# A change to a kernel

A Trainium2 kernel in raw Bass. Each change is traced through the code before it is run; then its result is given, and at the end why.

## The inputs

From the reference program:

~~~python
kernel_name = 'mk_flamingo_gated_d2_seqx_r4_fdd3f1'
~~~

The reference program's inputs, by name, type and shape:

~~~text
x: float32 [32, 128, 256]
ctx_1024: float32 [32, 128, 256]
mask_BxS2_ik0: int32 [32, 128]
g_xattn: float32 [2]
g_ffn: float32 [2]
L0_xattn_Wq: float32 [256, 256]
L0_xattn_bq: float32 [256]
L0_xattn_Wk: float32 [256, 256]
L0_xattn_bk: float32 [256]
L0_xattn_Wv: float32 [256, 256]
L0_xattn_bv: float32 [256]
L0_xattn_Wo: float32 [256, 256]
L0_xattn_bo: float32 [256]
L0_ffn_Wr: float32 [256, 8]
L0_ffn_br: float32 [8]
L0_ffn_W_up: float32 [4, 256, 682]
L0_ffn_b_up: float32 [4, 682]
L0_ffn_W_down: float32 [8, 682, 256]
L0_ffn_b_down: float32 [8, 256]
L1_xattn_w_sim: float32 [768]
L1_xattn_b_sim: float32 [1]
L1_xattn_W_qv: float32 [1024, 256]
L1_xattn_b_qv: float32 [256]
L1_ffn_wg: float32 [256, 8]
L1_ffn_W: float32 [8, 256, 256]
L1_ffn_b: float32 [8, 256]
~~~

## The kernel

This version passes the check below. Parts that the changes do not touch are left out, as marked.

~~~python
import numpy as np
import concourse.bass as bass
from concourse import mybir
from contextlib import ExitStack
F32 = mybir.dt.float32
BF16 = mybir.dt.bfloat16
I32 = mybir.dt.int32
ALU = mybir.AluOpType
ACT = mybir.ActivationFunctionType
AX = mybir.AxisListType
REDUCE_MAX = bass.bass_isa.ReduceOp.max
P = 128
BATCHES, SEQ, D = 32, 128, 256
TOKENS = BATCHES * SEQ
QUAD = 4
QT = QUAD * P
QUADS = TOKENS // QT
HALVES = D // P
HEADS, HD = 16, 16
EXPERTS = 8
CAP = TOKENS // EXPERTS
# ... lines 22 to 39 left out
def setup(nc, S, T):
    with ExitStack() as ctx:
        sem = ctx.enter_context(Semaphores(nc)).new
        mask_i = ctx.enter_context(nc.sbuf_tensor("mask_i", [BATCHES, SEQ], I32))
# ... lines 44 to 46 left out
        loaded, made, masked, stored, tanhed = (sem(n) for n in
# ... lines 48 to 60 left out
        def _(pool):
# ... lines 62 to 68 left out
            for m in (S["ident"], S["ident_b"]):
                nc.gpsimd.affine_select(out=m[:], in_=m[:], compare_op=ALU.not_equal, fill=1.0, base=0,
                                        pattern=[[-1, P]], channel_multiplier=1).then_inc(made, 1)
        @block.vector
        def _(dve):
            dve.wait_ge(loaded, 48)
            nc.vector.tensor_scalar(mask_add[:], mask_i[:], 0.0, MASKED, ALU.is_equal, ALU.mult).then_inc(masked, 1)
# ... lines 76 to 79 left out
def project_qkv(nc, S, T):
    with ExitStack() as ctx:
        sb = lambda n, s, d=F32: ctx.enter_context(nc.sbuf_tensor(n, s, d))
        sem = ctx.enter_context(Semaphores(nc)).new
# ... lines 84 to 101 left out
        weights = sem("pa_weights")
        x_in_s = [sem(f"pa_x{i}") for i in range(2)]
        c_in_s = [sem(f"pa_c{i}") for i in range(2)]
        stats_s, moments_s, rstd_s, xn_s = (sem(n) for n in ("pa_stats", "pa_moments", "pa_rstd", "pa_xn"))
        vareps_s = sem("pa_vareps")
        xt_ps, ct_ps, q_ps, k_ps, v_ps = (sem(n) for n in ("pa_xt_ps", "pa_ct_ps", "pa_q_ps", "pa_k_ps", "pa_v_ps"))
        xt_s, ct_s, hi_s, lo_s, v_s = (sem(n) for n in ("pa_xt", "pa_ct", "pa_hi", "pa_lo", "pa_v"))
        qk_out = [sem(f"pa_qk_out{i}") for i in range(2)]
        v_outs = [sem(f"pa_v_out{i}") for i in range(2)]
# ... lines 111 to 115 left out
        def _(sp):
            def load(q, par, first):
# ... lines 118 to 120 left out
                sp.dma_start(x_in[par][:], x_t[:, bass.ds(q * QUAD, QUAD), :]).then_inc(x_in_s[par], 16)
                sp.dma_start(c_in[par][:], c_t[:, bass.ds(q * QUAD, QUAD), :]).then_inc(c_in_s[par], 16)
            def store(q, par):
                sp.wait_ge(lo_s, 4 * q + 4)
                for j, name in enumerate(("qparts", "kparts")):
                    for h in range(HALVES):
                        sp.dma_start(T[name][:, h * P:(h + 1) * P, bass.ds(q * QT, QT)].rearrange("s p t -> p s t"),
                                     parts[par][:, j, h]).then_inc(qk_out[par], 16)
                sp.wait_ge(v_s, 2 * q + 2)
                sp.dma_start(v_t[:, bass.ds(q * QUAD, QUAD), :], v_out[par][:]).then_inc(v_outs[par], 16)
# ... lines 131 to 137 left out
            with sp.Fori(0, QUADS // 2 - 1) as pair:
# ... lines 139 to 147 left out
        def _(pool):
            with pool.Fori(0, QUADS) as q:
# ... lines 150 to 154 left out
        def _(dve):
# ... lines 156 to 163 left out
            def norm(q, par, first):
# ... lines 165 to 168 left out
                for t in range(QUAD):
                    ins = nc.vector.tensor_scalar(xn[par][:, t, :], x_in[par][:, t, :], moments[:, t, 0:1], rstd[:, t:t + 1],
                                                  ALU.subtract, ALU.mult)
                ins.then_inc(xn_s, 1)
            def quad(q, par, first, fresh, last=False):
# ... lines 174 to 178 left out
                if not last:
                    norm(q + 1, 1 - par, first)
                for h in range(HALVES):
                    dve.wait_ge(hi_s, 4 * q + (h + 1))
                    nc.vector.scalar_tensor_tensor(parts[par][:, 0, h, 1, :], ps_q[h][:], bias_qk[:, 0, h:h + 1],
                                                   parts[par][:, 0, h, 0, :], ALU.add, ALU.subtract).then_inc(lo_s, 1)
# ... lines 185 to 190 left out
                for h in range(HALVES):
                    dve.wait_ge(hi_s, 4 * q + (h + 3))
                    nc.vector.scalar_tensor_tensor(parts[par][:, 1, h, 1, :], ps_k[h][:], bias_qk[:, 1, h:h + 1],
                                                   parts[par][:, 1, h, 0, :], ALU.add, ALU.subtract).then_inc(lo_s, 1)
# ... lines 195 to 204 left out
            with dve.Fori(1, QUADS // 2 - 1) as pair:
# ... lines 206 to 209 left out
            quad(QUADS - 1, 1, False, False, last=True)
        @block.scalar
        def _(act):
            def quad(q, par, first):
# ... lines 214 to 218 left out
                for h in range(HALVES):
# ... lines 220 to 222 left out
                    nc.scalar.activation(parts[par][:, 0, h, 0, :], ps_q[h][:], ACT.Identity,
                                         bias=bias_qk[:, 0, h:h + 1]).then_inc(hi_s, 1)
                for h in range(HALVES):
                    act.wait_ge(k_ps, q + 1)
                    nc.scalar.activation(parts[par][:, 1, h, 0, :], ps_k[h][:], ACT.Identity,
                                         bias=bias_qk[:, 1, h:h + 1]).then_inc(hi_s, 1)
# ... lines 229 to 231 left out
            with act.Fori(1, QUADS // 2) as pair:
# ... lines 233 to 235 left out
        def _(pe):
# ... lines 237 to 274 left out
            with pe.Fori(1, QUADS // 2) as pair:
                for par in range(2):
                    quad(pair * 2 + par, par, pair * 16 + 16, False)
TILES = TOKENS // P
STACK = 3 * HD + 1
SLOTW = 32
class Step:
    def __init__(self, base, k):
        self.base, self.k = base, k
    def plus(self, d):
        return Step(self.base, self.k + d)
    def count(self, per, extra):
        return self.base * (4 * per) + (self.k * per + extra)
    def dma(self, slots, per=1):
        return self.base * (4 // slots * 16 * per) + 16 * per * (self.k // slots + 1)
    def exists(self):
        return not isinstance(self.base, int) or 0 <= self.base * 4 + self.k < TILES
    def tile(self):
        return self.base * 4 + self.k
# ... lines 294 to 296 left out
def steps(engine, emit, tail):
    for k in range(4):
        emit(Step(0, k))
    with engine.Fori(1, TILES // 4 - 1) as base:
        for k in range(4):
            emit(Step(base, k))
    for k in range(4 + tail):
        emit(Step(TILES // 4 - 1, k))
def attention(nc, S, T):
    ROWS, SHIFTED, HALF = 3 * HD + 1, 3 * HD + 3, 64
    PAIRS = HEADS // 2
    with ExitStack() as ctx:
        sb = lambda n, s, d=F32: ctx.enter_context(nc.sbuf_tensor(n, s, d))
        sem = ctx.enter_context(Semaphores(nc)).new
# ... lines 311 to 315 left out
        mask_i, masked = sb("b_mask_i", [BATCHES, P], I32), sb("b_masked", [BATCHES, P])
# ... lines 317 to 338 left out
        w_s, thbo_s, wide_s, mask_s, chain, key_ps, key_s = (sem("pb_" + n) for n in (
            "w", "thbo", "wide", "mask", "chain", "key_ps", "key"))
        ones_s = [sem(f"pb_ones{i}") for i in range(3)]
        q_in, k_in = [sem(f"pb_q{i}") for i in range(3)], [sem(f"pb_k{i}") for i in range(3)]
        nm_in, v_in_s, x_in_s = ([sem(f"pb_{n}{i}") for i in range(2)] for n in ("nm", "vin", "xin"))
        x1_out, xn_out = [sem(f"pb_x1out{i}") for i in range(2)], [sem(f"pb_xnout{i}") for i in range(2)]
        (s_ps, max_s, nm_hi_s, nm_s, nmT_ps, nmT_s, st_ps, exp_s, av_ps, ctxT_s, ctxT_ps, inv_s, attn_s, aT_ps, aT_s,
         o_ps, x1_s, stats_s, mom_s, ve_s, rstd_s, xn_s, xnT_ps, xnT_s, lg_ps, lg_s, vw_s, xb_s) = (
            sem("pb_" + n) for n in (
# ... lines 348 to 359 left out
        def rows_of(stack, t, h, n):
            base = h // PAIRS * HALF
            return stack[t // QUAD % 3][base:base + n, h % PAIRS, of_tile(t)]
        @block.sync
        def _(sp):
            def load_stacks(q, halves=(0, 1)):
# ... lines 366 to 368 left out
                for half in halves:
                    at = half * HALF
                    heads = lambda name, part: T[name][part, half * P:(half + 1) * P, toks].rearrange("(h r) t -> r h t", r=HD)
# ... lines 372 to 374 left out
                    for i, part in enumerate((0, 1, 0)):
                        sp.dma_start(ks[q % 3][at + i * HD:at + (i + 1) * HD, :, :], heads("kparts", part)).then_inc(k_in[q % 3], 16)
                    sp.dma_start(ks[q % 3][at + 3 * HD:at + ROWS, :, :], T["mask_row"][toks].unsqueeze(0).unsqueeze(0).broadcast_to(
# ... lines 378 to 426 left out
        def _(pool):
# ... lines 428 to 438 left out
            def split_max(t):
# ... lines 440 to 445 left out
                G.tensor_tensor(nm_parts[:, :, 1, :], both, nm_parts[:, :, 0, :], ALU.subtract).then_inc(nm_s, 1)
# ... lines 447 to 450 left out
            G.tensor_scalar(bo[:], bo[:], S["tanh_g"][:, 0:1], None, ALU.mult).then_inc(thbo_s, 1)
# ... lines 452 to 472 left out
        def _(dve):
            V = nc.vector
            def key_columns():
# ... lines 476 to 479 left out
                V.tensor_scalar(by_key[:, 0, :], masked[:], -1.0 / HD ** 0.5, 1.0 / HD ** 0.5, ALU.mult, ALU.add).then_inc(chain, 1)
                dve.wait_ge(chain, 2)
                V.tensor_scalar(floor[:], every[:], -MASKED, MASKED, ALU.mult, ALU.add).then_inc(chain, 1)
                dve.wait_ge(chain, 4)
                V.tensor_scalar(by_key[:, 1, :], masked[:], floor[:], None, ALU.mult).then_inc(chain, 1)
# ... lines 485 to 494 left out
            def normalise(t):
# ... lines 496 to 503 left out
                V.tensor_tensor(attn[:].rearrange("p (h d) -> p h d", h=HEADS), heads[:, :, 0:HD],
                                inv_sum[:].unsqueeze(2).broadcast_to([P, HEADS, HD]), ALU.mult).then_inc(attn_s, 1)
            def residual(t):
# ... lines 507 to 511 left out
                V.scalar_tensor_tensor(x1[t // 2 % 2][:, t % 2, :], ps_o, S["tanh_g"][:, 0:1], x_res[t // QUAD % 2][:, t % QUAD, :],
                                       ALU.mult, ALU.add).then_inc(x1_s, 1)
# ... lines 514 to 520 left out
            def norm(t):
# ... lines 522 to 525 left out
                V.tensor_scalar(xn[t // 2 % 2][:, t % 2, :], x1[t // 2 % 2][:, t % 2, :], moments[t % 2][:, 0:1], rstd[:],
                                ALU.subtract, ALU.mult).then_inc(xn_s, 1)
# ... lines 528 to 547 left out
        def _(act):
            A = nc.scalar
            ones = T["ones_row"][0:PAIRS * QT].rearrange("(a h t) -> a h t", a=1, h=PAIRS)
            for i in range(3):
                for half in range(2):
                    r = half * HALF + 3 * HD
                    act.dma_start(qs[i][r:r + 1, :, :], ones).then_inc(ones_s[i], 16)
                    act.dma_start(ks[i][r + 1:r + 3, :, :], ones.broadcast_to([2, PAIRS, QT])).then_inc(ones_s[i], 16)
# ... lines 556 to 561 left out
            def exponentials(t, u):
# ... lines 563 to 565 left out
                for b in range(2):
                    A.activation(probs[2 * u + b][:], ps_st[b][:].rearrange("p (h q) -> p h q", h=4), ACT.Exp,
                                 bias=key_cols[:, 1, t:t + 1], scale=key_cols[:, 0, t:t + 1]).then_inc(exp_s, 1)
# ... lines 569 to 685 left out
                if is_tile(s):
                    context(s, 1)
                t = s - 1
                if is_tile(t):
                    pe.wait_ge(attn_s, t + 1)
                    pe.wait_ge(nmT_s, min(t + 3, TILES))
                    for h in range(HALVES):
                        ins = M.transpose(ps_aT[:, h * P:(h + 1) * P], attn[:, h * P:(h + 1) * P], ident[:])
                    ins.then_inc(aT_ps, 1)
                t = s - 2
                if is_tile(t):
                    pe.wait_ge(xnT_s, t + 1)
                    pe.wait_ge(attn_s, min(t + 2, TILES))
                    for h in range(HALVES):
                        ins = M.matmul(ps_lg, xnT[:, h, :], wr[:, h, :], start=(h == 0), stop=(h == HALVES - 1))
                    ins.then_inc(lg_ps, 1)
# ... lines 702 to 708 stand in the diff
    nc.tensor.matmul(ps[:, 0:EXPERTS * TOK_T], tri[:], mask, start=True, stop=True)
    return nc.tensor.matmul(ps[:, EXPERTS * TOK_T:], ones[:], mask, start=True, stop=True)
def route_top_k(nc, S, T):
    E, TT, N = EXPERTS, TOK_T, EXPERTS * TOK_T
    with ExitStack() as ctx:
        sb = lambda n, s, d=F32: ctx.enter_context(nc.sbuf_tensor(n, s, d))
        sem = ctx.enter_context(Semaphores(nc)).new
        score = S["score"]
        s_et = score[:].rearrange("p t e -> p e t")
# ... lines 718 to 731 stand in the diff
        above, equal, chosen, early = (sb(n, [P, E, TT], BF16) for n in ("above", "equal", "chosen", "early"))
        scan = sb("scan", [P, E, TT])
        rank = sb("rank", [P, E, TT])
        n_above = sb("n_above", [P, E])
        pos_i, dig_i = sb("pos_i", [P, E, TT], I32), sb("dig_i", [P, 2, E, TT], I32)
        dig = sb("dig", [P, 2, E, TT], BF16)
        ramp_i, ramp = sb("ramp_i", [P, 32], I32), sb("ramp", [P, 32], BF16)
        tile_i, tile_no = sb("tile_i", [P, TT, 16], I32), sb("tile_no", [P, TT, 16], BF16)
        part_i, part_no = sb("part_i", [P, 1], I32), sb("part_no", [P, 1])
        hot_a = [sb(f"hot_a{i}", [P, TT, 32], BF16) for i in range(2)]
        hot_b = [sb(f"hot_b{i}", [P, TT, 16], BF16) for i in range(2)]
        hot_v = [sb(f"hot_v{i}", [P, TT, 2, 16], BF16) for i in range(2)]
        idx_b = sb("idx_b", [32, 4, E, 2, 4], BF16)
        idx_f = sb("idx_f", [P, E, 2, 4])
        spread = sb("spread", [32, 4, P], BF16)
# ... lines 747 to 759 stand in the diff
        def _(sp):
            sp.dma_start(T["slots"].rearrange("(t p) d -> p t d", p=P),
                         S["zero"][:].unsqueeze(1).broadcast_to([P, TOKENS // P, ROW1])).then_inc(cleared_s, 16)
            sp.wait_ge(sc_s, 1)
            sp.dma_start(T["rows0"].rearrange("(t p) d -> p t d", p=P)[:, :, D:ROW0], score[:]).then_inc(out_s, 16)
            sp.wait_ge(out_s, 16)
            sp.wait_ge(cleared_s, 16)
# ... lines 767 to 777 stand in the diff
            nc.gpsimd.memset(S["keep"][:], 1.0).then_inc(tab_s, 1)
            pool.wait_ge(tab_s, 3)
            nc.gpsimd.affine_select(out=S["before"][:], in_=S["before"][:], compare_op=ALU.is_gt, fill=0.0, base=0,
                                    pattern=[[1, P]], channel_multiplier=-1).then_inc(tab_s, 1)
            nc.gpsimd.affine_select(out=S["keep"][:], in_=S["keep"][:], compare_op=ALU.is_gt, fill=0.0, base=0,
                                    pattern=[[0, E], [1, TT]], channel_multiplier=0).then_inc(tab_s, 1)
            pool.wait_ge(sel_s, 1)
            nc.gpsimd.affine_select(out=spread[:], in_=spread[:], compare_op=ALU.not_equal, fill=1.0, base=0,
                                    pattern=[[-1, 4], [1, P]], channel_multiplier=-4).then_inc(sel_s, 1)
            for e in range(E):
                pool.wait_ge(hotb_s, e + 1)
                if e >= 2:
                    pool.wait_ge(idx_ps, e - 1)
                nc.gpsimd.tensor_tensor(hot_v[e % 2][:, :, 1, :], hot_b[e % 2][:], tile_no[:], ALU.mult).then_inc(hott_s, 1)
        @block.scalar
        def _(act):
            act.wait_ge(sub_s, 1)
# ... lines 795 to 801 stand in the diff
                    act.wait_ge(idx_ps, e - 1)
                nc.scalar.activation(hot_v[e % 2][:, :, 0, :], hot_b[e % 2][:], ACT.Copy, scale=part_no[:]).then_inc(hotv_s, 1)
# ... lines 804 to 819 stand in the diff
            V.tensor_tensor(ex[:], lg, tmax[:].unsqueeze(2).broadcast_to([P, TT, E]), ALU.subtract).then_inc(sub_s, 1)
            dve.wait_ge(ex_s, 1)
            V.tensor_reduce(tsum[:], ex[:], AX.X, ALU.add).then_inc(sum_s, 1)
            dve.wait_ge(sum_s, 1)
# ... lines 824 to 851 stand in the diff
            dve.wait_ge(thrb_s, 1)
            thr_et = thr_b[:].unsqueeze(2).broadcast_to([P, E, TT])
            V.tensor_tensor(above[:], s_et, thr_et, ALU.is_gt).then_inc(cmp_s, 1)
            V.tensor_tensor(equal[:], s_et, thr_et, ALU.is_equal).then_inc(cmp_s, 1)
            def ranks(ps_c, done):
                tot = ps_c[:, N:]
                V.tensor_tensor_scan(scan[:].rearrange("p e t -> p (e t)"), S["keep"][:].rearrange("p e t -> p (e t)"), tot, 0.0,
                                     ALU.mult, ALU.add).then_inc(scan_s, 1)
                dve.wait_ge(scan_s, done + 1)
                V.tensor_tensor(scan[:], scan[:], tot.rearrange("p (e t) -> p e t", e=E), ALU.subtract).then_inc(off_s, 1)
                dve.wait_ge(off_s, done + 1)
                V.tensor_tensor(rank[:], scan[:], ps_c[:, 0:N].rearrange("p (e t) -> p e t", e=E), ALU.add).then_inc(rank_s, 1)
                dve.wait_ge(rank_s, done + 1)
            dve.wait_ge(cnt1_s, 1)
            dve.wait_ge(tab_s, 5)
            V.tensor_reduce(n_above[:], ps_t[:, N:2 * N].rearrange("p (e t) -> p e t", e=E), AX.X, ALU.add).then_inc(red_s, 1)
            ranks(ps_c, 0)
            dve.wait_ge(red_s, 1)
            V.tensor_tensor(rank[:], rank[:], n_above[:].unsqueeze(2).broadcast_to([P, E, TT]), ALU.add).then_inc(early_s, 1)
            dve.wait_ge(early_s, 1)
            V.scalar_tensor_tensor(early[:].rearrange("p e t -> p (e t)"), rank[:].rearrange("p e t -> p (e t)"), CAP - 0.5,
                                   equal[:].rearrange("p e t -> p (e t)"), ALU.is_lt, ALU.mult).then_inc(mix_s, 1)
            dve.wait_ge(mix_s, 1)
            V.tensor_tensor(chosen[:], early[:], above[:], ALU.add).then_inc(ch_s, 1)
            dve.wait_ge(cnt2_s, 1)
            ranks(ps_i, 1)
            V.tensor_scalar(rank[:], rank[:], 2.0 * TOKENS, None, ALU.add).then_inc(pos_s, 1)
            dve.wait_ge(pos_s, 1)
            V.scalar_tensor_tensor(pos_i[:].rearrange("p e t -> p (e t)"), chosen[:].rearrange("p e t -> p (e t)"), -2.0 * TOKENS,
                                   rank[:].rearrange("p e t -> p (e t)"), ALU.mult, ALU.add).then_inc(posi_s, 1)
            dve.wait_ge(posi_s, 1)
            V.tensor_scalar(dig_i[:, 0], pos_i[:], 4, None, ALU.logical_shift_right).then_inc(dg_s, 1)
            V.tensor_scalar(dig_i[:, 1], pos_i[:], 15, None, ALU.bitwise_and).then_inc(dg_s, 1)
# ... lines 885 to 887 left out
            for e in range(E):
# ... lines 889 to 892 left out
                    dve.wait_ge(hotv_s, e - 1)
                V.tensor_tensor(hot_b[par][:], ramp[:, 0:16].unsqueeze(1).broadcast_to([P, TT, 16]),
                                dig[:, 1, e, :].unsqueeze(2).broadcast_to([P, TT, 16]), ALU.is_equal).then_inc(hotb_s, 1)
                V.tensor_tensor(hot_a[par][:], ramp[:].unsqueeze(1).broadcast_to([P, TT, 32]),
                                dig[:, 0, e, :].unsqueeze(2).broadcast_to([P, TT, 32]), ALU.is_equal).then_inc(hot_s, 1)
            dve.wait_ge(idx_ps, E)
            V.tensor_copy(idx_b[:].rearrange("a g e v c -> a e v g c"),
                          ps_n[0:32, 0:E * 32].rearrange("a (e v g c) -> a e v g c", e=E, v=2, g=4)).then_inc(idxf_s, 1)
            dve.wait_ge(spr_ps, 1)
            V.tensor_copy(idx_f[:], ps_c[:, 0:E * 8].rearrange("p (e v c) -> p e v c", e=E, v=2)).then_inc(idxi_s, 1)
            dve.wait_ge(idxi_s, 1)
            V.scalar_tensor_tensor(S["idx"][:], idx_f[:, :, 1, :], float(P), idx_f[:, :, 0, :], ALU.mult, ALU.add)
        @block.tensor
        def _(pe):
            pe.wait_ge(sc_s, 1)
            for j in range(2):
# ... lines 909 to 918 stand in the diff
            pe.wait_ge(tab_s, 5)
            pe.wait_ge(thrb_s, 1)
            flat = lambda m: m[:].rearrange("p e t -> p (e t)")
            nc.tensor.matmul(ps_t[:, N:2 * N], S["ones_b"][:], flat(above), start=True, stop=True)
            running_count(nc, flat(equal), S["before"], S["ones_b"], ps_c).then_inc(cnt1_s, 1)
            pe.wait_ge(ch_s, 1)
            running_count(nc, flat(chosen), S["before"], S["ones_b"], ps_i).then_inc(cnt2_s, 1)
            for e in range(E):
                pe.wait_ge(hot_s, e + 1)
                pe.wait_ge(hotv_s, e + 1)
                pe.wait_ge(hott_s, e + 1)
                for t in range(TT):
                    ins = nc.tensor.matmul(ps_n[0:32, e * 32:(e + 1) * 32], hot_a[e % 2][:, t, :],
                                           hot_v[e % 2][:, t].rearrange("p v b -> p (v b)"), start=(t == 0), stop=(t == TT - 1))
                ins.then_inc(idx_ps, 1)
            pe.wait_ge(idxf_s, 1)
# ... lines 935 to 939 left out
def expert_choice_ffn(nc, S, T):
    MT = -(-FFN // P)
    LAST = FFN - (MT - 1) * P
    ST = CAP // P
    with ExitStack() as ctx:
        sb = lambda n, s, d=F32: ctx.enter_context(nc.sbuf_tensor(n, s, d))
        two = lambda n, s, d=F32: [sb(f"{n}{i}", s, d) for i in range(2)]
        sem = ctx.enter_context(Semaphores(nc)).new
        ident = S["ident"]
        rows, gate = two("rows", [P, ST, ROW0]), two("gate", [P, ST])
        gT = two("gT", [P, HALVES, CAP])
        w_up, b_up, w_dn = two("w_up", [P, HALVES, FFN]), two("b_up", [P, MT]), two("w_dn", [P, MT, D])
        mid = [[sb(f"mid{i}_{m}", [P if m < MT - 1 else 64, CAP]) for m in range(MT)] for i in range(2)]
# ... lines 953 to 955 left out
        rows_in = [[sem(f"pd_rows{i}_{c}") for c in range(ST)] for i in range(2)]
        up_in, b_in, dn_in = ([sem(f"pd_{n}{i}") for i in range(2)] for n in ("up", "b_in", "dn"))
        added, one_s, t_ps, gT_s, gate_s, u_ps, mid_s, y_ps, y_s = (sem("pd_" + n) for n in (
# ... lines 959 to 990 left out
        def _(pool):
            def gather(e):
# ... lines 993 to 995 left out
                for c in range(ST):
                    pool.indirect_dma_start(
                        out=rows[e % 2][:, c, :], out_offset=None, in_=T["rows0"],
                        in_offset=bass.IndirectOffsetOnAxis(ap=S["idx"][:, e, c:c + 1], axis=0)).then_inc(rows_in[e % 2][c], 16)
            def add(e):
                for c in range(ST):
# ... lines 1002 to 1004 left out
                    pool.indirect_dma_start(
                        out=T["resid"], out_offset=bass.IndirectOffsetOnAxis(ap=S["idx"][:, e, c:c + 1], axis=0),
# ... lines 1007 to 1015 left out
        def _(dve):
            for i in range(2):
                nc.vector.memset(mid[i][MT - 1][:], 1.0).then_inc(one_s, 1)
            def prepare(e):
# ... lines 1020 to 1028 left out
                nc.vector.tensor_scalar(gate[i][:], rows[i][:, :, D + e], S["tanh_g"][:, 2:3], None, ALU.mult).then_inc(gate_s, 1)
            prepare(0)
            for e in range(EXPERTS):
# ... lines 1032 to 1034 left out
                for c in range(ST):
# ... lines 1036 to 1038 left out
                    nc.vector.tensor_scalar(y[e % 2][:, c, :], here(c), gate[e % 2][:, c:c + 1], None, ALU.mult).then_inc(y_s, 1)
        @block.scalar
        def _(act):
            act.wait_ge(one_s, 2)
            for e in range(EXPERTS):
# ... lines 1044 to 1049 left out
                for m in range(MT):
# ... lines 1051 to 1054 left out
                    nc.scalar.activation(mid[i][m][0:n, :], ps_u[k % 4][0:n, :], ACT.Silu, bias=b_up[e // 2 % 2][0:n, m:m + 1]).then_inc(mid_s, 1)
        @block.tensor
        def _(pe):
# ... lines 1058 to 1065 left out
            def up(e):
# ... lines 1067 to 1088 left out
            for e in range(EXPERTS):
                up(e)
# ... lines 1091 to 1094 left out
DROPPED = 2 * TOKENS
def deep_steps(engine, emit, head, tail):
    for k in range(-head, 8):
        emit(Step(0, k))
    with engine.Fori(2, TILES // 4 - 1) as base:
        for k in range(4):
            emit(Step(base, k))
    for k in range(4 + tail):
        emit(Step(TILES // 4 - 1, k))
def bidirectional_attention(nc, S, T):
    E = EXPERTS
    with ExitStack() as ctx:
        sb = lambda n, s, d=F32: ctx.enter_context(nc.sbuf_tensor(n, s, d))
        two = lambda n, s, d=F32: [sb(f"{n}{i}", s, d) for i in range(2)]
        sem = ctx.enter_context(Semaphores(nc)).new
# ... lines 1110 to 1140 left out
        rev_i, rev = sb("r_rev_i", [P, QUAD, E], I32), sb("r_rev", [P, QUAD, E])
        base_i, base = sb("r_base_i", [P, QUAD, E], I32), sb("r_base", [P, QUAD, E])
        tok_i = sb("r_tok_i", [P, TILES], I32)
# ... lines 1144 to 1146 left out
        rank, kept, place = sb("r_rank", [P, QUAD, E]), sb("r_kept", [P, QUAD, E]), sb("r_place", [P, QUAD, E])
        slot = sb("r_slot", [P, QUAD])
        dest = sb("r_dest", [P, TILES, 1], I32)
# ... lines 1150 to 1152 left out
        wf_s, w_s, thb_s, tab_s, mid_ps, mid_s = (sem("pe_" + n) for n in ("wf", "w", "thb", "tab", "mid_ps", "mid"))
        x_in_s, c_in_s = [sem(f"pe_xin{i}") for i in range(3)], [sem(f"pe_cin{i}") for i in range(3)]
        (st_s, mom_s, ve_s, rstd_s, shift_s, enc_s, prod_s, s1_s, te_ps, tc_ps, encT_s, cT_s, encW_s, sim_ps, max_s, exp_s, inv_s,
         an_s, at_ps, aT_s, v_s, vt_ps, vtop_s, vexp_s, vinv_s, vrow_s, batt_ps, batt_s, hc_ps, hcol_s, wc_s, hq_ps, hqT_s, ehqT_s,
         xb_s, out_ps, x3_s, st4_s, mom4_s, ve4_s, rstd4_s, x3_ps, x3T_s, lg_ps, lgs_s, stored_s) = (sem("pe_" + n) for n in (
# ... lines 1158 to 1160 left out
        sub_s, pexp_s, chosen_s, cnt_ps, counted_s, slot_s, dest_s, sent_s, chain, put_chain = (sem("pr_" + n) for n in (
# ... lines 1162 to 1169 left out
        over_d = lambda m: m.unsqueeze(1).broadcast_to([P, QUAD, D])
# ... lines 1171 to 1205 left out
        def _(pool):
            G = nc.gpsimd
            G.memset(ones[:], 1.0).then_inc(tab_s, 1)
            G.iota(rev_i[:], [[0, QUAD], [-1, E]], base=E, channel_multiplier=0).then_inc(tab_s, 1)
            G.iota(base_i[:], [[0, QUAD], [CAP, E]], base=-DROPPED, channel_multiplier=0).then_inc(tab_s, 1)
            G.iota(tok_i[:], [[-P, TILES]], base=TOKENS, channel_multiplier=-1).then_inc(tab_s, 1)
# ... lines 1212 to 1223 left out
            def elementwise(q, j):
# ... lines 1225 to 1228 left out
                G.tensor_tensor(ehqT[q % 2][:, :, cols], hqT[q % 2][:, :, cols], encT[q % 2][:, :, cols], ALU.mult).then_inc(ehqT_s, 1)
            for s in range(FIRST, LAST):
                if s == -1:
                    pool.wait_ge(w_s, 80)
                    G.tensor_scalar(b_qv[:], b_qv[:], S["tanh_g"][:, 1:2], None, ALU.mult).then_inc(thb_s, 1)
# ... lines 1234 to 1240 left out
                if is_quad(u):
# ... lines 1242 to 1244 left out
                    G.tensor_tensor(prod[:], enc[u % 2][:], over_d(w1_row[:]), ALU.mult).then_inc(prod_s, 1)
# ... lines 1246 to 1248 left out
                if is_quad(u):
                    pool.wait_ge(dest_s, u + 1)
                    for t in range(u * QUAD, (u + 1) * QUAD):
                        pool.indirect_dma_start(out=T["slots"], out_offset=bass.IndirectOffsetOnAxis(ap=dest[:, t, :], axis=0),
                                                in_=rows[:, t, :], in_offset=None,
                                                bounds_check=TOKENS - 1, oob_is_err=False).then_inc(sent_s, 16)
# ... lines 1255 to 1262 left out
        def _(dve):
            V = nc.vector
            LINKS = 6
            over_e = lambda m: m[:].unsqueeze(2).broadcast_to([P, QUAD, E])
# ... lines 1267 to 1271 left out
            def row_max(q):
# ... lines 1273 to 1276 left out
                V.scalar_tensor_tensor(v[:], s1[q % 2][:], b_sim[:], neg_max[q % 2][:], ALU.add, ALU.subtract).then_inc(v_s, 1)
            def scaled_logits(u):
                dve.wait_ge(lg_ps, u + 1)
                dve.wait_ge(rstd4_s, u + 1)
                V.tensor_tensor(lgs[:], ps_m[:, 0:QUAD * E].rearrange("p (t e) -> p t e", e=E),
                                rows[:, tiles_of(u), D + 1].unsqueeze(2).broadcast_to([P, QUAD, E]), ALU.mult).then_inc(lgs_s, 1)
                dve.wait_ge(lgs_s, u + 1)
                link(u, 1, V.tensor_reduce(tmax[:], lgs[:], AX.X, ALU.max))
                V.tensor_tensor(prob[:], lgs[:], over_e(tmax), ALU.subtract).then_inc(sub_s, 1)
            def weights_of_keys(q):
# ... lines 1287 to 1289 left out
                V.tensor_tensor(a_n[:], a_w[q % 2][:], inv[:].unsqueeze(2).broadcast_to([P, QUAD, P]), ALU.mult).then_inc(an_s, 1)
# ... lines 1291 to 1293 left out
            def weights_of_rows(q):
# ... lines 1295 to 1297 left out
                V.tensor_scalar(v_row[:], v_exp[:], v_inv[:], None, ALU.mult).then_inc(vrow_s, 1)
# ... lines 1299 to 1301 left out
            def residual(q, j):
# ... lines 1303 to 1305 left out
                V.scalar_tensor_tensor(rows[:, pair, 0:D], ps_o[j][:].rearrange("p (t d) -> p t d", d=D), S["tanh_g"][:, 1:2],
                                       xb[q % 2][:, 2 * j:2 * j + 2, :], ALU.mult, ALU.add).then_inc(x3_s, 1)
# ... lines 1308 to 1325 left out
            def shifts(q):
                dve.wait_ge(rstd_s, q + 1)
                dve.wait_ge(mom_s, q + 1)
                V.scalar_tensor_tensor(shift[q % 2][:], moments[q % 2][:, :, 0], -1.0, rstd[q % 2][:], ALU.mult, ALU.mult).then_inc(shift_s, 1)
# ... lines 1330 to 1333 left out
            def fold(q, t):
                if q >= 2:
                    dve.wait_ge(out_ps, 2 * (q - 2) + 2)
                for h in range(HALVES):
                    V.scalar_tensor_tensor(w_c[q % 2][:, t, h, :], w_f[:, 3, h, :], hc_col[:, t, h:h + 1], w_f[:, 0, h, :],
                                           ALU.mult, ALU.add).then_inc(wc_s, 1)
            def weigh(q):
                for h in range(HALVES):
                    dve.wait_ge(encT_s, 2 * q + h + 1)
                    V.tensor_scalar(encW[:, h, :], encT[q % 2][:, h, :], w_sim[:, 2, h:h + 1], w_sim[:, 1, h:h + 1],
                                    ALU.mult, ALU.add).then_inc(encW_s, 1)
            def choose(u):
                V.tensor_tensor(first[:], lgs[:], over_e(tmax), ALU.is_equal).then_inc(chain, 1)
                dve.wait_ge(chain, u * LINKS + 2)
                link(u, 3, V.tensor_tensor(first[:], first[:], rev[:], ALU.mult))
# ... lines 1349 to 1353 left out
                V.tensor_scalar(rows[:, tiles_of(u), D + 2], gate[:], S["tanh_g"][:, 3:4], None, ALU.mult)
            def put(u):
                dve.wait_ge(cnt_ps, u + 1)
                V.tensor_tensor(rank[:], counts(0), seen[:].unsqueeze(1).broadcast_to([P, QUAD, E]), ALU.add).then_inc(counted_s, 1)
# ... lines 1358 to 1360 left out
                V.tensor_tensor(place[:], rank[:], base[:], ALU.add)
                V.scalar_tensor_tensor(flat(kept), flat(rank), CAP - 0.5, flat(chosen), ALU.is_lt, ALU.mult).then_inc(put_chain, 1)
                dve.wait_ge(put_chain, 2 * u + 1)
                V.tensor_tensor(place[:], place[:], kept[:], ALU.mult).then_inc(put_chain, 1)
# ... lines 1365 to 1367 left out
                V.tensor_scalar(dest[:, tiles_of(u), 0], slot[:], float(DROPPED), None, ALU.add).then_inc(dest_s, 1)
            dve.wait_ge(tab_s, 4)
            V.tensor_copy(rev[:], rev_i[:])
            V.tensor_copy(base[:], base_i[:])
            V.memset(seen[:], 0.0)
            V.tensor_copy(rows[:, :, D + 3], tok_i[:])
            for s in range(FIRST, LAST):
# ... lines 1375 to 1392 left out
                if s == -2:
                    dve.wait_ge(w_s, 80)
                    dve.wait_ge(mid_ps, 1)
                    for h in range(HALVES):
                        V.scalar_tensor_tensor(wg_mid[:, h, :], ps_m[:, 0:E], -1.0 / D, wg[:, h, :], ALU.mult, ALU.add).then_inc(mid_s, 1)
# ... lines 1398 to 1417 left out
        def _(act):
            A = nc.scalar
            def normalise(q):
# ... lines 1421 to 1425 left out
                for t in range(QUAD):
                    A.activation(enc[q % 2][:, t, :], x_in[q % 3][:, t, :], ACT.Identity, bias=shift[q % 2][:, t:t + 1],
                                 scale=rstd[q % 2][:, t:t + 1]).then_inc(enc_s, 1)
            for s in range(FIRST, LAST):
                if is_quad(s + 1):
                    normalise(s + 1)
                if is_quad(s):
# ... lines 1433 to 1435 left out
                    for t in range(QUAD):
                        A.activation(a_w[s % 2][:, t, :], ps_s[:, t * P:(t + 1) * P], ACT.Exp, bias=neg_max[s % 2][:, t:t + 1],
                                     accum_out=row_sum[s % 2][:, t:t + 1]).then_inc(exp_s, 1)
# ... lines 1439 to 1441 left out
                if is_quad(s):
                    act.wait_ge(vtop_s, s + 1)
                    A.activation(v_exp[:], ps_m[0:QUAD, 0:P], ACT.Exp, bias=v_top[:], accum_out=v_sum[:]).then_inc(vexp_s, 1)
                u = s + 1
                if is_quad(u):
# ... lines 1447 to 1449 left out
                    for t in range(QUAD):
                        A.activation(prod[:, t, :], prod[:, t, :], ACT.Copy, accum_out=s1[u % 2][:, t:t + 1]).then_inc(s1_s, 1)
# ... lines 1452 to 1471 left out
        def _(pe):
# ... lines 1473 to 1563 left out
            def count(u):
# ... lines 1565 to 1580 left out
            for s in range(FIRST, LAST):
# ... lines 1582 to 1607 left out
                if is_quad(s - 2):
                    count(s - 2)
def first_choice_ffn(nc, S, T):
    ST = CAP // P
    with ExitStack() as ctx:
        sb = lambda n, s, d=F32: ctx.enter_context(nc.sbuf_tensor(n, s, d))
        two = lambda n, s, d=F32: [sb(f"{n}{i}", s, d) for i in range(2)]
        sem = ctx.enter_context(Semaphores(nc)).new
        rows, xn = [sb(f"g_rows{i}", [P, ST, ROW1]) for i in range(4)], [sb(f"g_xn{i}", [P, ST, D]) for i in range(3)]
        rT = two("g_rT", [P, HALVES, CAP])
        w, bias = ([sb(f"g_{n}{i}", s) for i in range(4)] for n, s in (("w", [P, HALVES, D]), ("b", [P, D])))
        yb, y, idx = two("g_yb", [P, ST, D]), two("g_y", [P, ST, D]), two("g_idx", [P, ST], I32)
        ps = [ctx.enter_context(nc.psum_tensor(f"pg{i}", [P, 512], F32)) for i in range(8)]
        sent = [sem(f"pg_sent{i}") for i in range(2)]
        in_s, w_in = ([sem(f"pg_{n}{i}") for i in range(4)] for n in ("in", "w"))
        xn_s, t_ps, rT_s, y_ps, yb_s, y_s, idx_s = (sem("pg_" + n) for n in ("xn", "t_ps", "rT", "y_ps", "yb", "y", "idx"))
# ... lines 1624 to 1626 left out
        def _(sp):
            def emit(e, par, first, last):
                if e >= 4:
                    sp.wait_ge(y_s, (e - 3) * ST)
                sp.dma_start(rows[e % 4][:], slots_t[:, bass.ds(e * ST, ST), :]).then_inc(in_s[e % 4], 16)
                sp.dma_start(w[e % 4][:], T["W1"][bass.ds(e, 1)].rearrange("a (h p) n -> p (a h) n", p=P)).then_inc(w_in[e % 4], 16)
                sp.dma_start(bias[e % 4][:], T["b1"][bass.ds(e, 1), :].rearrange("a n -> (a n)").partition_broadcast(P)).then_inc(w_in[e % 4], 16)
# ... lines 1634 to 1636 left out
        def _(pool):
            for e in range(EXPERTS):
                pool.wait_ge(idx_s, e + 1)
                for c in range(ST):
                    pool.wait_ge(y_s, e * ST + c + 1)
                    pool.indirect_dma_start(out=T["out"], out_offset=bass.IndirectOffsetOnAxis(ap=idx[e % 2][:, c:c + 1], axis=0),
                                            in_=y[e % 2][:, c, :], in_offset=None,
                                            bounds_check=TOKENS - 1, oob_is_err=False).then_inc(sent[e % 2], 16)
# ... lines 1645 to 1647 left out
        def _(act):
            def emit(e, par, first, last):
# ... lines 1650 to 1657 left out
        def _(dve):
            def norm(e):
# ... lines 1660 to 1662 left out
                for c in range(ST):
                    nc.vector.tensor_scalar(xn[e % 3][:, c, :], rows[e % 4][:, c, 0:D], rows[e % 4][:, c, D:D + 1], rows[e % 4][:, c, D + 1:D + 2],
                                            ALU.subtract, ALU.mult).then_inc(xn_s, 1)
            def emit(e, par, first, last):
# ... lines 1667 to 1670 left out
                nc.vector.tensor_scalar(idx[par][:], rows[e % 4][:, :, D + 3], -1.0, float(TOKENS), ALU.mult, ALU.add).then_inc(idx_s, 1)
                dve.wait_ge(w_in[e % 4], 32 * (e // 4 + 1))
                for j in range(2):
                    dve.wait_ge(y_ps, e * 2 + (j + 1))
                    nc.vector.tensor_tensor(yb[par][:, 2 * j:2 * j + 2, :], ps[4 + par * 2 + j][:].rearrange("p (c d) -> p c d", c=2),
                                            bias[e % 4][:].unsqueeze(1).broadcast_to([P, 2, D]), ALU.add).then_inc(yb_s, 1)
                    dve.wait_ge(yb_s, e * 2 + (j + 1))
                    for c in (2 * j, 2 * j + 1):
                        nc.vector.scalar_tensor_tensor(y[par][:, c, :], yb[par][:, c, :], rows[e % 4][:, c, D + 2:D + 3],
                                                       rows[e % 4][:, c, 0:D], ALU.mult, ALU.add).then_inc(y_s, 1)
# ... lines 1681 to 1685 left out
        def _(pe):
# ... lines 1687 to 1694 left out
            def emit(e, par, first, last):
                if not last:
# ... lines 1697 to 1710 left out
def program(nc, T):
    with ExitStack() as ctx:
        def keep(name, shape, dtype=F32):
            return ctx.enter_context(nc.sbuf_tensor("s_" + name, shape, dtype))
# ... lines 1715 to 1721 left out
        with ExitStack() as routed:
            S["score"] = routed.enter_context(nc.sbuf_tensor("s_score", [P, TILES, EXPERTS], F32))
            S["idx"] = routed.enter_context(nc.sbuf_tensor("s_idx", [P, EXPERTS, CAP // P], I32))
# ... lines 1725 to 1728 left out
def kernel(**inputs):
    import concourse.bacc as bacc
    from concourse.bass_utils import run_bass_kernel_spmd
    laid = {
        "x": inputs["x"].reshape(TOKENS, D), "ctx": inputs["ctx_1024"].reshape(TOKENS, D), "mask": inputs["mask_BxS2_ik0"],
# ... lines 1734 to 1759 left out
~~~

## The check

Each version is built for the chip and then run in the instruction-level simulator with its race detector on. The run must end, and the outputs must be finite and agree with the reference within bounds. A version can fail by a data race, a semaphore race, a deadlock, NaN or inf, wrong values, a read of memory that it has not written, or a refusal by the build. The simulator fills memory that was never written with NaN and refuses most reads of bytes that still belong to an earlier tile.

## Change 1, to the kernel above

~~~diff
--- before.py
+++ after.py
@@ -702,7 +702,7 @@
 ROW0 = D + EXPERTS
 KEY_BITS = 30
 ROUNDS = KEY_BITS // 2
-UNROLL = 5
+HIGH, LOW = 8, 7
 SEG = P // EXPERTS
 TOK_T = TOKENS // P
 def running_count(nc, mask, tri, ones, ps):
@@ -718,14 +718,19 @@
         tmax, tsum = sb("tmax", [P, TT]), sb("tsum", [P, TT])
         ex = sb("ex", [P, TT, E])
         keys = sb("keys", [P, 2 * P])
-        junk = sb("junk", [P, 3, 2 * P], BF16)
+        junk, junk_a = sb("junk", [P, 2, 2 * P], BF16), sb("junk_a", [P, 2 * P], BF16)
         diff_i = sb("diff_i", [P, P], I32)
         same = sb("same", [P, P], BF16)
-        shift_i, one_i, bit_i = (sb(n, [P, ROUNDS, 3], I32) for n in ("shift_i", "one_i", "bit_i"))
+        shift_i, one_i, bit_i = (sb(n, [P, ROUNDS], I32) for n in ("shift_i", "one_i", "bit_i"))
         bit_f = sb("bit_f", [P, ROUNDS])
-        thr, cand, step = (sb(n, [P, w], I32) for n, w in (("thr", 1), ("cand", 3), ("step", 1)))
-        count = sb("count", [P, 3], BF16)
-        count_f = sb("count_f", [P, 3])
+        ways = sb("ways", [P, 2, 4])
+        moves = sb("moves", [P, ROUNDS, 2, 4])
+        limit = sb("limit", [P, 3])
+        high_i, low_i = sb("high_i", [P, 2 * P], I32), sb("low_i", [P, 2 * P], I32)
+        high, low, part = sb("high", [P, 2 * P]), sb("low", [P, 2 * P]), sb("part", [P, 2 * P])
+        cand, base, below = [sb(f"cand{i}", [P, 4]) for i in range(2)], sb("base", [P, 4]), sb("below", [P, 1])
+        found, found_i, thr = sb("found", [P, 1]), sb("found_i", [P, 2], I32), sb("thr", [P, 1], I32)
+        count = [sb(f"count{i}", [P, 3], BF16) for i in range(2)]
         reached, n_reached = sb("reached", [P, 3], BF16), sb("n_reached", [P, 1])
         thr_row = sb("thr_row", [E, P])
         thr_b = sb("thr_b", [P, E])
@@ -747,13 +752,15 @@
         ps = [ctx.enter_context(nc.psum_tensor(f"pc{i}", [P, 512], F32)) for i in range(5)]
         ps_k, ps_n, ps_t, ps_c, ps_i = ps
         (mx_s, sub_s, ex_s, sum_s, rec_s, sc_s, keyT_s, key_s, iota_s, tab_s, bit_s, thr0_s, cand_s, cnt_s, cntb_s, tot_s,
-         step_s, thr_s, row_s, thrT_s, thrb_s, cmp_s, cnt1_s, red_s, scan_s, off_s, rank_s, early_s, mix_s, ch_s, cnt2_s, pos_s,
+         thr_s, row_s, thrT_s, thrb_s, cmp_s, cnt1_s, red_s, scan_s, off_s, rank_s, early_s, mix_s, ch_s, cnt2_s, pos_s,
          posi_s, dg_s, dgb_s, hot_s, hotb_s, hotv_s, hott_s, idx_ps, idxf_s, idxi_s, out_s, in_s) = (
             sem("pc_" + n) for n in (
                 "mx", "sub", "ex", "sum", "rec", "sc", "keyT", "key", "iota", "tab", "bit", "thr0", "cand", "cnt", "cntb",
-                "tot", "step", "thr", "row", "thrT", "thrb", "cmp", "cnt1", "red", "scan", "off", "rank", "early", "mix",
+                "tot", "thr", "row", "thrT", "thrb", "cmp", "cnt1", "red", "scan", "off", "rank", "early", "mix",
                 "ch", "cnt2", "pos", "posi", "dg", "dgb", "hot", "hotb", "hotv", "hott", "idx_ps", "idxf", "idxi", "out", "in"))
         cleared_s, reach_s, sel_s = sem("pc_cleared"), sem("pc_reach"), sem("pc_sel")
+        moves_s, split_s, base_s, cnta_s, end_s, ways_s = (sem("pc_" + n) for n in ("moves", "split", "base", "cnta", "end", "ways"))
+        candidates = lambda i: i + 4 if i < HIGH else i + 7
         spr_ps = sem("pc_spr_ps")
         block = ctx.enter_context(nc.Block())
         @block.sync
@@ -767,11 +774,17 @@
         @block.gpsimd
         def _(pool):
             nc.gpsimd.iota(diff_i[:], [[-1, P]], base=P, channel_multiplier=1).then_inc(iota_s, 1)
-            nc.gpsimd.iota(shift_i[:], [[-2, ROUNDS], [0, 3]], base=KEY_BITS - 2, channel_multiplier=0).then_inc(iota_s, 1)
-            nc.gpsimd.iota(one_i[:], [[0, ROUNDS], [1, 3]], base=1, channel_multiplier=0).then_inc(iota_s, 1)
+            nc.gpsimd.iota(shift_i[:, 0:HIGH], [[-2, HIGH]], base=2 * HIGH - 2, channel_multiplier=0).then_inc(iota_s, 1)
+            nc.gpsimd.iota(shift_i[:, HIGH:], [[-2, LOW]], base=2 * LOW - 2, channel_multiplier=0).then_inc(iota_s, 1)
+            nc.gpsimd.iota(one_i[:], [[0, ROUNDS]], base=1, channel_multiplier=0).then_inc(iota_s, 1)
             nc.gpsimd.iota(ramp_i[:], [[1, 32]], base=0, channel_multiplier=0).then_inc(iota_s, 1)
             nc.gpsimd.iota(tile_i[:], [[1, TT], [0, 16]], base=0, channel_multiplier=0).then_inc(iota_s, 1)
             nc.gpsimd.iota(part_i[:], [[0, 1]], base=0, channel_multiplier=1).then_inc(iota_s, 1)
+            for c in range(4):
+                nc.gpsimd.memset(ways[:, 0, c:c + 1], (1.0, 1.0, 1.0, -1.0)[c]).then_inc(ways_s, 1)
+                nc.gpsimd.memset(ways[:, 1, c:c + 1], (-0.75, -1.5, -2.25, 2.25)[c]).then_inc(ways_s, 1)
+            for c in range(3):
+                nc.gpsimd.memset(limit[:, c:c + 1], (CAP - 0.5, CAP - 0.5, 2.0 * CAP - TOKENS - 1.0)[c]).then_inc(ways_s, 1)
             nc.gpsimd.memset(spread[:], 0.0).then_inc(sel_s, 1)
             nc.gpsimd.memset(S["ones_b"][:], 1.0).then_inc(tab_s, 1)
             nc.gpsimd.memset(S["before"][:], 1.0).then_inc(tab_s, 1)
@@ -795,7 +808,16 @@
             nc.scalar.activation(ex[:], ex[:], ACT.Exp).then_inc(ex_s, 1)
             act.wait_ge(keyT_s, 1)
             nc.scalar.activation(keys[:], ps_k[:, 0:2 * P], ACT.Copy).then_inc(key_s, 1)
-            act.wait_ge(bit_s, 8)
+            act.wait_ge(split_s, 2)
+            for i in range(ROUNDS):
+                if i == HIGH:
+                    act.wait_ge(split_s, 6)
+                act.wait_ge(cand_s, candidates(i))
+                if i >= 2:
+                    act.wait_ge(tot_s, i - 1)
+                nc.scalar.activation(junk_a[:], (high if i < HIGH else part)[:], ACT.Sign, bias=cand[i % 2][:, 3:4],
+                                     accum_out=count[i % 2][:, 2:3]).then_inc(cnta_s, 1)
+            act.wait_ge(bit_s, 7)
             for e in range(E):
                 act.wait_ge(hotb_s, e + 1)
                 if e >= 2:
@@ -804,16 +826,20 @@
         @block.vector
         def _(dve):
             V = nc.vector
-            dve.wait_ge(iota_s, 6)
+            dve.wait_ge(iota_s, 7)
             V.tensor_scalar(diff_i[:], diff_i[:], E - 1, None, ALU.bitwise_and).then_inc(bit_s, 1)
             V.tensor_tensor(bit_i[:], one_i[:], shift_i[:], ALU.logical_shift_left).then_inc(bit_s, 1)
             dve.wait_ge(bit_s, 2)
             V.tensor_scalar(same[:], diff_i[:], 0.0, None, ALU.is_equal).then_inc(bit_s, 1)
-            V.tensor_copy(bit_f[:], bit_i[:, :, 0]).then_inc(bit_s, 1)
+            V.tensor_copy(bit_f[:], bit_i[:]).then_inc(bit_s, 1)
             V.tensor_copy(ramp[:], ramp_i[:]).then_inc(bit_s, 1)
             V.tensor_copy(tile_no[:], tile_i[:]).then_inc(bit_s, 1)
             V.tensor_copy(part_no[:], part_i[:]).then_inc(bit_s, 1)
-            V.memset(thr[:], 0).then_inc(bit_s, 1)
+            dve.wait_ge(bit_s, 7)
+            dve.wait_ge(ways_s, 11)
+            V.tensor_tensor(moves[:], bit_f[:].unsqueeze(2).unsqueeze(3).broadcast_to([P, ROUNDS, 2, 4]),
+                            ways[:].unsqueeze(1).broadcast_to([P, ROUNDS, 2, 4]), ALU.mult).then_inc(moves_s, 1)
+            dve.wait_ge(moves_s, 1)
             lg = S["logits"][:]
             V.tensor_reduce(tmax[:], lg, AX.X, ALU.max).then_inc(mx_s, 1)
             dve.wait_ge(mx_s, 1)
@@ -824,28 +850,62 @@
             V.reciprocal(tsum[:], tsum[:]).then_inc(rec_s, 1)
             dve.wait_ge(rec_s, 1)
             V.tensor_tensor(score[:], ex[:], tsum[:].unsqueeze(2).broadcast_to([P, TT, E]), ALU.mult).then_inc(sc_s, 1)
+            def first_candidates(i):
+                for c in range(3):
+                    V.tensor_scalar(cand[i % 2][:, c:c + 1], bit_f[:, i:i + 1], c + 1.0, None, ALU.mult).then_inc(cand_s, 1)
+                V.tensor_scalar(cand[i % 2][:, 3:4], bit_f[:, i:i + 1], -3.0, 0.5, ALU.mult, ALU.add).then_inc(cand_s, 1)
+            def search_round(i, keys_of, last):
+                dve.wait_ge(cand_s, candidates(i))
+                if i >= 2:
+                    dve.wait_ge(tot_s, i - 1)
+                for c in range(2):
+                    V.tensor_scalar(junk[:, c, :], keys_of[:], cand[i % 2][:, c:c + 1], None, ALU.is_ge, ALU.add,
+                                    accum_out=count[i % 2][:, c:c + 1]).then_inc(cnt_s, 1)
+                if last:
+                    V.tensor_scalar(below[:], cand[i % 2][:, 0:1], -1.0, None, ALU.add).then_inc(base_s, 1)
+                else:
+                    V.tensor_tensor(base[:], cand[i % 2][:], moves[:, i, 1, :], ALU.add).then_inc(base_s, 1)
+                if i == 0:
+                    V.tensor_scalar(low_i[:], keys[:].bitcast(I32), (1 << 2 * LOW) - 1, None, ALU.bitwise_and).then_inc(split_s, 1)
+                if i == 1:
+                    dve.wait_ge(split_s, 3)
+                    V.tensor_copy(low[:], low_i[:]).then_inc(split_s, 1)
+                dve.wait_ge(base_s, i + 1)
+                dve.wait_ge(tot_s, i + 1)
+                V.scalar_tensor_tensor(reached[:], ps_n[:, 0:3], 0.0, limit[:], ALU.add, ALU.is_ge,
+                                       accum_out=n_reached[:]).then_inc(reach_s, 1)
+                dve.wait_ge(reach_s, i + 1)
+                if last:
+                    V.tensor_tensor(found[:], n_reached[:], below[:], ALU.add).then_inc(end_s, 1)
+                else:
+                    V.scalar_tensor_tensor(cand[(i + 1) % 2][:], moves[:, i, 0, :], n_reached[:], base[:],
+                                           ALU.mult, ALU.add).then_inc(cand_s, 1)
+            first_candidates(0)
             dve.wait_ge(key_s, 1)
-            dve.wait_ge(bit_s, 8)
-            with dve.Fori(0, ROUNDS // UNROLL) as r:
-                for u in range(UNROLL):
-                    i = r * UNROLL + u
-                    done = r * UNROLL + (u + 1)
-                    V.tensor_tensor(cand[:], thr[:].broadcast_to([P, 3]), bit_i[:, bass.ds(i, 1), :].rearrange("p a c -> p (a c)"),
-                                    ALU.bitwise_or).then_inc(cand_s, 1)
-                    dve.wait_ge(cand_s, done)
-                    for c in range(3):
-                        V.tensor_scalar(junk[:, c, :], keys[:], cand[:, c:c + 1].bitcast(F32), None, ALU.is_ge, ALU.add,
-                                        accum_out=count_f[:, c:c + 1]).then_inc(cnt_s, 1)
-                    dve.wait_ge(cnt_s, r * (3 * UNROLL) + 3 * (u + 1))
-                    V.tensor_copy(count[:], count_f[:]).then_inc(cntb_s, 1)
-                    dve.wait_ge(tot_s, done)
-                    V.tensor_scalar(reached[:], ps_n[:, 0:3], CAP - 0.5, None, ALU.is_ge, ALU.add,
-                                    accum_out=n_reached[:]).then_inc(reach_s, 1)
-                    dve.wait_ge(reach_s, done)
-                    V.tensor_scalar(step[:], n_reached[:], bit_f[:, bass.ds(i, 1)], None, ALU.mult).then_inc(step_s, 1)
-                    dve.wait_ge(step_s, done)
-                    V.tensor_tensor(thr[:], thr[:], step[:], ALU.bitwise_or).then_inc(thr_s, 1)
-                    dve.wait_ge(thr_s, done)
+            V.tensor_scalar(high_i[:], keys[:].bitcast(I32), 2 * LOW, None, ALU.logical_shift_right).then_inc(split_s, 1)
+            dve.wait_ge(split_s, 1)
+            V.tensor_copy(high[:], high_i[:]).then_inc(split_s, 1)
+            dve.wait_ge(split_s, 2)
+            for i in range(HIGH):
+                search_round(i, high, i == HIGH - 1)
+            dve.wait_ge(end_s, 1)
+            dve.wait_ge(split_s, 4)
+            V.tensor_scalar(part[:], high[:], found[:], float(1 << 2 * LOW), ALU.subtract, ALU.mult).then_inc(split_s, 1)
+            dve.wait_ge(cnta_s, HIGH)
+            first_candidates(HIGH)
+            V.tensor_copy(found_i[:, 0:1], found[:]).then_inc(end_s, 1)
+            dve.wait_ge(split_s, 5)
+            V.tensor_tensor(part[:], part[:], low[:], ALU.add).then_inc(split_s, 1)
+            dve.wait_ge(end_s, 2)
+            V.tensor_scalar(found_i[:, 0:1], found_i[:, 0:1], 2 * LOW, None, ALU.logical_shift_left).then_inc(end_s, 1)
+            dve.wait_ge(split_s, 6)
+            for i in range(HIGH, ROUNDS):
+                search_round(i, part, i == ROUNDS - 1)
+            dve.wait_ge(end_s, 4)
+            V.tensor_copy(found_i[:, 1:2], found[:]).then_inc(end_s, 1)
+            dve.wait_ge(end_s, 5)
+            V.tensor_tensor(thr[:], found_i[:, 0:1], found_i[:, 1:2], ALU.bitwise_or).then_inc(thr_s, 1)
+            dve.wait_ge(thr_s, 1)
             V.tensor_copy(thr_row[:], thr[0:E, :].bitcast(F32).broadcast_to([E, P])).then_inc(row_s, 1)
             dve.wait_ge(thrT_s, 1)
             V.tensor_copy(thr_b[:], ps_t[:, 0:E]).then_inc(thrb_s, 1)
@@ -909,10 +969,13 @@
                 ins = nc.tensor.transpose(ps_k[:, j * P:(j + 1) * P], score[:, j * SEG:(j + 1) * SEG, :].rearrange("p t e -> p (t e)"),
                                           S["ident"][:])
             ins.then_inc(keyT_s, 1)
-            pe.wait_ge(bit_s, 8)
-            with pe.Fori(0, ROUNDS) as i:
-                pe.wait_ge(cntb_s, i + 1)
-                nc.tensor.matmul(ps_n[:, 0:3], same[:], count[:], start=True, stop=True).then_inc(tot_s, 1)
+            pe.wait_ge(bit_s, 7)
+            for i in range(ROUNDS):
+                pe.wait_ge(cnta_s, i + 1)
+                pe.wait_ge(cnt_s, 2 * i + 2)
+                if i >= 1:
+                    pe.wait_ge(reach_s, i)
+                nc.tensor.matmul(ps_n[:, 0:3], same[:], count[i % 2][:], start=True, stop=True).then_inc(tot_s, 1)
             pe.wait_ge(row_s, 1)
             nc.tensor.transpose(ps_t[:, 0:E], thr_row[:], S["ident"][0:E, 0:E]).then_inc(thrT_s, 1)
             pe.wait_ge(cmp_s, 2)
~~~

### Trace

1. The diff, in order.
   - Constants: `UNROLL` goes; `HIGH, LOW = 8, 7` arrive, with `ROUNDS` = 15.
   - Buffers: `junk` becomes [P,2,256] plus `junk_a`; `shift_i/one_i/bit_i` become [P,15]. New are `ways`, `moves`, `limit`, `high_i`, `low_i`, `high`, `low`, `part`, two `cand` [P,4], `base`, `below`, `found`, `found_i`, two BF16 `count`. `count_f` and `step` go.
   - Semaphores: `step_s` goes; `moves_s, split_s, base_s, cnta_s, end_s, ways_s` arrive.
   - Pool: seven iotas, eleven memsets. ACT: 15 Sign activations. DVE: constants, two unrolled searches, the merge. PE: 15 unrolled matmuls into `ps_n[:, 0:3]`.

2. Setup counts. The iotas are diff, two shift halves, one, ramp, tile and part: 7, matching `dve.wait_ge(iota_s, 7)`. `ways` takes 4×2 memsets and `limit` 3, so 11, matching `ways_s`. `bit_s` gets diff, bit_i, same, bit_f, ramp, tile_no, part_no: 7, and every printed wait of 8 became 7. `bit_i` is read after `bit_s` 2. `moves` reads `bit_f` and `ways` after both waits, and `moves_s` 1 is awaited. The broadcasts have three free dims of 15, 2, 4, all of them steps along the partition, with dim 0 the partitions.

3. Is the search arithmetic right? Shifts are 14, 12, ..., 0 for eight rounds, then 12, ..., 0 for seven, so bits run 16384..1 and 4096..1. A score of at most 1.0 has bits at most 0x3F800000, below 2^30; shifted right by 14 it is under 2^16, exact in F32. With prefix T, `cand` = T+bit, T+2bit, T+3bit, and column 3 is -(T+3bit)+0.5. The next round needs T+n·bit+c·bit/4, that is, cand + n·bit − 0.75c·bit: −0.75, −1.5, −2.25. Column 3 needs +2.25bit − n·bit. These are exactly the `ways` rows. Round 0 with n=2: the first candidate is 16384 − 12288 + 32768 = 36864 = 32768 + 4096, as required.

4. Sign count. Sign(high + bias) is never 0 because of the 0.5, so a partition gives 2·pos − 256, even, between −256 and 256: exact in BF16. Columns 0 and 1 are at most 256, exact as well. Sixteen partitions share a residue under `same`, so the total is 2·pos − 4096; with pos ≥ 512 it is ≥ −3072. The limit is 1024 − 4096 − 1 = −3073. It agrees.

5. The last rounds and the merge. At i=7 bit is 1, `below` = T+1−1 = T, and `found` = T+n. Then `part` = (high − found)·16384 + low. Equal highs give low; lower highs give a value below 0; higher ones at least 16384, above every low candidate. Rounding beyond 2^24 cannot bring such a value under 16384. At i=14 `below` comes from `cand[0]`, again with bit 1. `thr` = found<<14 | low part; the shift and OR act on I32 raw bits, and the Trainium skill states that such operations are exact on the 32-bit lane.

6. `cand_s`. `first_candidates(0)` gives 4 = candidates(0). Round 0 ends at 5 = candidates(1); round 6 at 11 = candidates(7) = 7+4. Round 7 adds none. `first_candidates(8)` gives 15 = 8+7. Round 13 ends at 21 = candidates(14). All increments are DVE's.

7. Can the handshake stall? Round 0: ACT waits `split_s` 2 and `cand_s` 4, gives `cnta_s` 1. DVE gives `cnt_s` 2. PE waits those and gives `tot_s` 1. DVE waits `base_s` 1 and `tot_s` 1, gives `reach_s` 1, then `cand_s` 5. Round 8: ACT needs `split_s` 6; DVE before it needs `end_s` 1, `split_s` 4 (from rounds 0 and 1), and `cnta_s` 8, all behind round 7, and its own `split_s` 5. PE at i=8 needs `cnta_s` 9, `cnt_s` 18, `reach_s` 8. Round 14: 15, 30, 14. Nothing waits in a circle.

8. Is `count[i%2]` rewritten while PE reads it? Both DVE and ACT wait `tot_s` ≥ i−1 for i ≥ 2, so matmul i−2 has completed. `ps_n` is rewritten by matmul i after `reach_s` ≥ i, the completion of DVE's PSUM read of round i−1. That also keeps the two engines off one bank, the collision the Trainium skill warns of.

9. Is `cand` rewritten under ACT? Round i writes `cand[(i+1)%2]`, last read in round i−1; `tot_s` i+1 lies behind `cnta_s` i+1. `first_candidates(8)` writes `cand[0]`, read in round 6, and waits `cnta_s` 8. DVE's own reads for `base` are covered by `base_s`.

10. Same-engine hazards, since the Trainium skill says DVE's drain does not make a read after write safe. `base` and `n_reached` are behind `base_s` and `reach_s`; `base` is overwritten only after `cand_s` shows its reader done. In round 8 `n_reached` is rewritten after `end_s` 1, which completes its `found` reader. `found` is rewritten in round 14; its readers are behind `split_s` 5 and `end_s` 2, both awaited. `junk` is repeated only after the previous `tot_s`. `junk_a` on ACT: `cand_s` candidates(i) lies behind `tot_s` i, or `cnta_s` 8 at i=8.

11. `split_s`: high_i 1, high 2, low_i 3, low 4, part 5, part+low 6; each consumer waits for its number. `end_s`: found 1, copy 2, shift 3, found 4, copy 5; the final OR waits 5. `thr_row` waits `thr_s` 1.

12. Legality. `keys` comes from ACT before `key_s`. Sign with a [P,1] bias and an accumulator output is an ordinary ACTIVATE. `scalar_tensor_tensor` takes one PSUM and one SBUF input, within the one-PSUM-input rule. Its `accum_out` must be a sum; the lines print no reduction operator, and the Trainium skill does not say which one it uses.

13. Is a BF16 `accum_out` accepted? The earlier code accumulated into F32 `count_f` and then copied; here `count[i % 2][:, c:c + 1]` is BF16. Values are exact by step 4. Whether a low-precision allowance encloses these calls is in omitted lines; no printed line shows a refusal. This stays a residual risk.

14. Space: five 4-byte [P,256] buffers add 5 KiB per partition and the rest well under 1 KiB; a sum of the phase cannot be formed, and the growth is small.

15. Weighing: counts, arithmetic and orderings all close. The riskiest new access is ACT's write of `count[i%2][:, 2:3]` beside PE's read, closed by `act.wait_ge(tot_s, i - 1)`. The residual doubts are the BF16 accumulator and the summing of `accum_out`. The forecast is a pass.

Verdict before the run: it passes the check (chance of passing: 80 in 100).

### Result

The version was refused by the build.

~~~text
ValueError: Not accumulating in float32! This might be a precision bug. Fix or silence `with nc.allow_low_precision(reason=...):`
  line 1820, in kernel: program(nc, T)
  line 1788, in program: route_top_k(nc, S, T)
  line 805, in route_top_k: @block.scalar
  line 818, in _: nc.scalar.activation(junk_a[:], (high if i < HIGH else part)[:], ACT.Sign, bias=cand[i % 2][:, 3:4],
~~~

## Trying a fix

Step 13 flagged this: "Not accumulating in float32!" at line 818 is the Sign call's `accum_out` into BF16 `count`; the two DVE accumulators write BF16 `count` too. A repair must supply an F32 `count`; F32 `same` then matches it in the matmul without another copy or semaphore.

~~~diff
--- before.py
+++ after.py
@@ -721,5 +721,5 @@
         junk, junk_a = sb("junk", [P, 2, 2 * P], BF16), sb("junk_a", [P, 2 * P], BF16)
         diff_i = sb("diff_i", [P, P], I32)
-        same = sb("same", [P, P], BF16)
+        same = sb("same", [P, P])
         shift_i, one_i, bit_i = (sb(n, [P, ROUNDS], I32) for n in ("shift_i", "one_i", "bit_i"))
         bit_f = sb("bit_f", [P, ROUNDS])
@@ -731,5 +731,5 @@
         cand, base, below = [sb(f"cand{i}", [P, 4]) for i in range(2)], sb("base", [P, 4]), sb("below", [P, 1])
         found, found_i, thr = sb("found", [P, 1]), sb("found_i", [P, 2], I32), sb("thr", [P, 1], I32)
-        count = [sb(f"count{i}", [P, 3], BF16) for i in range(2)]
+        count = [sb(f"count{i}", [P, 3]) for i in range(2)]
         reached, n_reached = sb("reached", [P, 3], BF16), sb("n_reached", [P, 1])
         thr_row = sb("thr_row", [E, P])
~~~

All three accumulator columns become F32, and both matmul operands share that dtype. The counts stay exact integers and every wait stands unchanged. `same` grows by 256 bytes per partition and each `count` by 6, a small addition. The remaining risk is a fault hidden behind the first refusal, chiefly the `accum_out` of `scalar_tensor_tensor`, whose reduction no printed line names, or the BF16 output `junk_a`. A pass is more likely than not. Chance of passing: 77 in 100.

The patched version passed the check.

The run confirms that the build accepts F32 `count` and F32 `same` and that the check then passes; the patched version was not run on a chip. The patch cures the fault for the check and gives up the BF16 matmul operands. The `same` hunk was not tested alone, so its need is not proven. The try says that a repair must supply an F32 `count`; that is too strict. A copy from an F32 accumulator to BF16 `count`, as before the change, or the allowance that the message names would also answer this refusal.

## Why change 1 failed

The builder refuses an activation's accumulator output that is not float32 unless `nc.allow_low_precision(reason=...)` encloses the instruction; the rule comes from the message. Before the change, `count_f = sb("count_f", [P, 3])`, F32 by the default of `sb`, took the sums, and `V.tensor_copy(count[:], count_f[:])` narrowed them for the matmul. The change removes that pair. No run shows whether the DVE calls would be refused next.

On a chip. The build refuses this version, so no program exists and nothing reaches a chip.

The trace in hindsight. Step 13 reached the deciding place and left it open: it put the allowance in "omitted lines" and wrote "no printed line shows a refusal". An allowance is a `with` around the call. Inside `route_top_k` the lines are printed from `@block.scalar` through `for i in range(ROUNDS):` down to the activation, and the body of `def search_round` is printed whole; neither has one. A `with` around the call of `route_top_k` or of `program` would enclose these calls too, and lines there are left out, so step 13 was right that the printed lines do not settle the question; the message does. Step 4 argued that the values are exact, but exactness does not satisfy a check on dtype.

Step 12 called the Sign activation "an ordinary ACTIVATE" without looking at the dtype of its accumulator. Its doubt over the `scalar_tensor_tensor` accumulator did not come about: the patched version keeps that line unchanged and passes. Step 15 listed the BF16 accumulator as a doubt and still forecast a pass.

To carry over. When a change redirects an `accum_out` from an F32 tile to one of another dtype, look for `nc.allow_low_precision` around the instruction and around the calls of the functions that hold it. Proving the sums exact does not stand in for it; without it an activation's accumulator has to be F32.
